# A change to a kernel

A Trainium2 kernel in raw Bass for eight cores. Each change is traced through the code before it is run; then its result is given, and at the end why.

## The reference

~~~python
import numpy as np
import jax
import jax.numpy as jnp
def _softmax(x, axis=-1):
    return jax.nn.softmax(x, axis=axis)
def _gelu(x):
    return jax.nn.gelu(x, approximate=True)
def _silu(x):
    return jax.nn.silu(x)
def _sigmoid(x):
    return jax.nn.sigmoid(x)
def _layernorm(x, axis=-1, eps=1e-5):
    m = jnp.mean(x, axis=axis, keepdims=True)
    v = jnp.var(x, axis=axis, keepdims=True)
    return (x - m) / jnp.sqrt(v + eps)
def _scatter_add(tgt, idx, src, axis=0):
    return tgt.at[idx].add(src)
def _segment_sum(src, seg, n):
    return jax.ops.segment_sum(src, seg, n)
kernel_name = 'mk_recurrent_d1_jaxref_1024_081333'
def setup_inputs(seed: int = 0):
    np.random.seed(seed)
    _w = jnp.asarray
    def _L0_attn_setup():
        import jax, jax.numpy as jnp
        import numpy as np
        D_MODEL = 1024
        D_STATE = 16
        D_CONV = 4
        EXPAND = 2
        D_INNER = D_MODEL * EXPAND
        BATCH = 4
        SEQ = 2048
        DT_MIN = 0.001
        key = jax.random.key(seed)
        ks = jax.random.split(key, 8)
        x = jax.random.normal(ks[0], (BATCH, SEQ, D_MODEL), dtype=jnp.float32)
        in_proj_w = jax.random.normal(ks[1], (2 * D_INNER, D_MODEL), jnp.float32) / np.sqrt(D_MODEL)
        in_proj_b = jnp.zeros((2 * D_INNER,), jnp.float32)
        conv_w = jax.random.normal(ks[2], (D_INNER, 1, D_CONV), jnp.float32) / np.sqrt(D_CONV)
        conv_b = jnp.zeros((D_INNER,), jnp.float32)
        A_log = -jnp.exp(jax.random.normal(ks[3], (D_INNER, D_STATE), jnp.float32) / np.sqrt(D_STATE))
        B_param = jax.random.normal(ks[4], (D_INNER, D_STATE), jnp.float32) / np.sqrt(D_STATE)
        C_param = jax.random.normal(ks[5], (D_INNER, D_STATE), jnp.float32) / np.sqrt(D_STATE)
        log_dt = jnp.full((D_INNER,), np.log(DT_MIN), jnp.float32)
        out_proj_w = jax.random.normal(ks[6], (D_MODEL, D_INNER), jnp.float32) / np.sqrt(D_INNER)
        out_proj_b = jnp.zeros((D_MODEL,), jnp.float32)
        return {'x': x, 'in_proj_w': in_proj_w, 'in_proj_b': in_proj_b, 'conv_w': conv_w, 'conv_b': conv_b, 'A_log': A_log, 'B_param': B_param, 'C_param': C_param, 'log_dt': log_dt, 'out_proj_w': out_proj_w, 'out_proj_b': out_proj_b}
    _L0_attn_in = _L0_attn_setup()
    def _L0_ffn_setup():
        import jax, jax.numpy as jnp
        import numpy as np
        DIM = 1024
        HIDDEN = 3072
        SCALE = 1.0 / 127.0
        def _dequant(w_int, dtype):
            return w_int.astype(dtype) * jnp.asarray(SCALE, dtype)
        key = jax.random.key(seed)
        k_x, k_g, k_u, k_d = jax.random.split(key, 4)
        x = jax.random.normal(k_x, (4, 2048, DIM), dtype=jnp.float32)
        w_gate = jax.random.randint(k_g, (HIDDEN, DIM), -127, 128, dtype=jnp.int32)
        w_up = jax.random.randint(k_u, (HIDDEN, DIM), -127, 128, dtype=jnp.int32)
        w_down = jax.random.randint(k_d, (DIM, HIDDEN), -127, 128, dtype=jnp.int32)
        return {'x': x, 'w_gate': w_gate, 'w_up': w_up, 'w_down': w_down}
    _L0_ffn_in = _L0_ffn_setup()
    _d = {
        "L0_attn_x": _L0_attn_in["x"],
        "L0_attn_in_proj_w": _L0_attn_in["in_proj_w"],
        "L0_attn_in_proj_b": _L0_attn_in["in_proj_b"],
        "L0_attn_conv_w": _L0_attn_in["conv_w"],
        "L0_attn_conv_b": _L0_attn_in["conv_b"],
        "L0_attn_A_log": _L0_attn_in["A_log"],
        "L0_attn_B_param": _L0_attn_in["B_param"],
        "L0_attn_C_param": _L0_attn_in["C_param"],
        "L0_attn_log_dt": _L0_attn_in["log_dt"],
        "L0_attn_out_proj_w": _L0_attn_in["out_proj_w"],
        "L0_attn_out_proj_b": _L0_attn_in["out_proj_b"],
        "L0_ffn_w_gate": _L0_ffn_in["w_gate"],
        "L0_ffn_w_up": _L0_ffn_in["w_up"],
        "L0_ffn_w_down": _L0_ffn_in["w_down"],
    }
    _x0 = _d["L0_attn_x"]
    _d["L0_attn_x"] = jax.random.normal(jax.random.fold_in(jax.random.key(seed), 1), (16, 2048, 1024), dtype=_x0.dtype)
    del _x0
    return _d
def reference(L0_attn_x, L0_attn_in_proj_w, L0_attn_in_proj_b, L0_attn_conv_w, L0_attn_conv_b, L0_attn_A_log, L0_attn_B_param, L0_attn_C_param, L0_attn_log_dt, L0_attn_out_proj_w, L0_attn_out_proj_b, L0_ffn_w_gate, L0_ffn_w_up, L0_ffn_w_down):
    def _L0_attn_ref(x, in_proj_w, in_proj_b, conv_w, conv_b, A_log, B_param, C_param, log_dt, out_proj_w, out_proj_b):
        import jax, jax.numpy as jnp
        import numpy as np
        D_MODEL = 1024
        D_STATE = 16
        D_CONV = 4
        EXPAND = 2
        D_INNER = D_MODEL * EXPAND
        BATCH = 4
        SEQ = 2048
        DT_MIN = 0.001
        silu = jax.nn.silu
        batch, seq_len, _ = x.shape
        xp = x @ in_proj_w.T + in_proj_b
        x1, x2 = jnp.split(xp, 2, axis=-1)
        u = jnp.transpose(x1, (0, 2, 1))
        u = jax.lax.conv_general_dilated(u, conv_w, window_strides=(1,), padding=[(D_CONV - 1, 0)], dimension_numbers=('NCH', 'OIH', 'NCH'), feature_group_count=D_INNER)
        u = u + conv_b[None, :, None]
        u = silu(jnp.transpose(u, (0, 2, 1)))
        dt = jnp.exp(log_dt)
        A = jnp.exp(A_log)
        dA = jnp.exp(dt[:, None] * A)
        dB = dt[:, None] * B_param
        def step(h, u_t):
            h = dA * h + dB * u_t[..., None]
            y = jnp.einsum('bdn,dn->bd', h, C_param)
            return (h, y)
        h0 = jnp.zeros((batch, D_INNER, D_STATE), x.dtype)
        _, ys = jax.lax.scan(step, h0, jnp.transpose(u, (1, 0, 2)))
        x_ssm = jnp.transpose(ys, (1, 0, 2))
        x_gated = x_ssm * silu(x2)
        return x_gated @ out_proj_w.T + out_proj_b
    def _L0_ffn_ref(x, w_gate, w_up, w_down):
        import jax, jax.numpy as jnp
        import numpy as np
        DIM = 1024
        HIDDEN = 3072
        SCALE = 1.0 / 127.0
        def _dequant(w_int, dtype):
            return w_int.astype(dtype) * jnp.asarray(SCALE, dtype)
        wg = _dequant(w_gate, x.dtype)
        wu = _dequant(w_up, x.dtype)
        wd = _dequant(w_down, x.dtype)
        gate = jnp.einsum('bsd,hd->bsh', x, wg)
        up = jnp.einsum('bsd,hd->bsh', x, wu)
        h = jax.nn.silu(gate) * up
        return jnp.einsum('bsh,dh->bsd', h, wd)
    x = L0_attn_x
    xn = _layernorm(x, axis=-1)
    s = _L0_attn_ref(xn, L0_attn_in_proj_w, L0_attn_in_proj_b, L0_attn_conv_w, L0_attn_conv_b, L0_attn_A_log, L0_attn_B_param, L0_attn_C_param, L0_attn_log_dt, L0_attn_out_proj_w, L0_attn_out_proj_b)
    g = _silu(_L0_ffn_ref(xn, L0_ffn_w_gate, L0_ffn_w_up, L0_ffn_w_down))
    x = x + s * g
    return x
~~~

## The kernel

This version passes the check below. Parts that the changes do not touch are left out, as marked.

~~~python
import numpy as np
import ml_dtypes
from contextlib import ExitStack
import concourse.bass as bass
import concourse.mybir as mybir
from concourse.bass_utils import run_bass_kernel_spmd
F32 = mybir.dt.float32
BF16 = mybir.dt.bfloat16
I32 = mybir.dt.int32
AF = mybir.ActivationFunctionType
ALU = mybir.AluOpType
B, S, D = 16, 2048, 1024
NCORES = 8
BPC = B // NCORES
DI = 2048
NST = 16
NI = DI // 128
NK = D // 128
HID = 3072
NH = HID // 128
L = 128
NC = BPC * S // L
TOK = BPC * S
NQ = TOK // 128
NP = TOK // 512
NB = TOK // 1024
EPS = 1e-5
QD = 1.0 / 127.0
NE = 24
PRK = 12
# ... lines 31 to 36 stand in the diff
XH = 4 + S
def fillers(i):
    x2 = [("x2", i, p) for p in range(NP)]
    if i + 2 < NI:
        x1 = [("x1", i + 2, p) for p in range(NP)]
    else:
        first = 2 * (i + 2 - NI)
        x1 = [(what, 1, mh, p) for mh in (first, first + 1) for what in ("gate", "up") for p in range(2)]
    return {(st, k): (x1 + x2)[2 * st + k] for st in range(8) for k in range(2)}
def gated_rest(nb):
    return range(4 if nb == 1 else 0, NH)
def first_gated():
    for p in range(2):
        for mh in range(2):
            yield ("gate", 0, mh, p)
            yield ("up", 0, mh, p)
    for mh in range(2, NH):
        for what in ("gate", "up"):
            for p in range(2):
                yield (what, 0, mh, p)
def gemm_order():
    for key in first_gated():
        yield key
    for p in range(NP):
        yield ("x1", 0, p)
    for tt in range(8):
        for half in range(2):
            yield ("f2", 0, tt, half)
    for p in range(NP):
        yield ("x1", 1, p)
    for i in range(NI):
        at = fillers(i)
        for st in range(8):
            for k in range(2):
                if (st, k) in at:
                    yield at[st, k]
    for nb in range(1, NB):
        for mh in gated_rest(nb):
            for p in range(2):
                yield ("gate", nb, mh, p)
            for p in range(2):
                yield ("up", nb, mh, p)
        for tt in range(8):
            for half in range(2):
                yield ("f2", nb, tt, half)
    for q in range(NQ):
        for half in range(2):
            yield ("e", q, half)
def ring_order():
    for q in range(NQ):
        yield ("xn", q)
    for k in range(8):
        yield ("conv", 0, k)
        if k >= 1:
            yield ("ut", 0, k - 1)
        if k == 5:
            yield ("wt", 0, 0)
            yield ("wt", 0, 1)
    yield ("ut", 0, 7)
    for k in range(2):
        yield ("s", 0, k)
# ... lines 98 to 112 stand in the diff
def slab_order():
    for mh in range(NH):
        yield ("gate", 0, mh)
        yield ("up", 0, mh)
    yield ("x1", 0)
    yield ("x1", 1)
    for i in range(NI):
        seen = set()
        for key in fillers(i).values():
            name = key[:2] if key[0] in ("x1", "x2") else key[:3]
            if name not in seen:
                seen.add(name)
                yield name
    for nb in range(1, NB):
        for mh in gated_rest(nb):
            yield ("gate", nb, mh)
            yield ("up", nb, mh)
def build_nc():
    nc = bass.Bass("TRN2", target_bir_lowering=False, detect_race_conditions=True)
    def dram_in(name, shape, dt):
        return nc.dram_tensor(name, shape, dt, kind="ExternalInput")
    x = dram_in("x", [BPC, S, D], F32)
    winr = dram_in("winr", [32, 128, 1024], F32)
    woutt = dram_in("woutt", [16, 128, 1024], F32)
    wgr = dram_in("wgr", [NH, 128, 1024], I32)
    wur = dram_in("wur", [NH, 128, 1024], I32)
    wdt = dram_in("wdt", [NH, 128, 1024], I32)
    bout = dram_in("bout", [1, 1024], F32)
    pack_dr = dram_in("pack", [128, sum(n for _, n in PACK)], F32)
    parm_dr = dram_in("parm", [128, sum(n for _, n in PARM)], F32)
# ... lines 143 to 149 stand in the diff
    x_rows = x.rearrange("b (k t) d -> t (b k) d", t=L)
    out_rows = out.rearrange("b (k t) d -> t (b k) d", t=L)
    with ExitStack() as es:
        def sem(name):
            return es.enter_context(nc.semaphore(name))
        def sbuf(scope, name, shape, dt):
            return scope.enter_context(nc.sbuf_tensor(name, shape, dt))
        def columns(tensor, table):
            at, lo = {}, 0
            for name, n in table:
                at[name] = tensor[:, lo:lo + n]
                lo += n
            return at
        pack = sbuf(es, "pack_sb", [128, sum(n for _, n in PACK)], F32)
        pbf = sbuf(es, "pbf_sb", [128, sum(n for _, n in PBF)], BF16)
        xnt = sbuf(es, "xnt", [128, NK * TOK], BF16)
        dal = sbuf(es, "dal", [128, 256], F32)
        cbm = sbuf(es, "cbm", [128, 512], F32)
        wt = sbuf(es, "wt", [128, 2048], BF16)
        wsl = sbuf(es, "wsl", [128, 4 * 1024], BF16)
# ... lines 170 to 176 left out
        parm = sbuf(ep, "parm_sb", [128, sum(n for _, n in PARM)], F32)
        dta = sbuf(ep, "dta", [128, 256], F32)
        e127 = sbuf(ep, "e127", [128, 256], F32)
        ed1 = sbuf(ep, "ed1", [128, 256], F32)
        tmp1 = sbuf(ep, "tmp1", [128, 256], F32)
        ep.close()
        eo = ExitStack()
        xo = sbuf(eo, "xo", [128, 3 * 1024], F32)
        eac = sbuf(eo, "eac", [128, 2 * 512], F32)
        eo.close()
        x1h = sbuf(es, "x1h", [128, 2 * BPC * XH], BF16)
        et = ExitStack()
        e_sb = sbuf(et, "e_sb", [128, 2 * 16 * NE], F32)
        f_sb = sbuf(et, "f_sb", [128, 256], F32)
        et.close()
        bob = sbuf(es, "bob", [128, 1024], F32)
        ea = ExitStack()
        sx2 = sbuf(ea, "sx2", [128, TOK], BF16)
        w_sb = sbuf(ea, "w_sb", [128, 2 * 2048], BF16)
        h_sb = sbuf(ea, "h_sb", [128, 2 * 1028], BF16)
# ... lines 197 to 203 stand in the diff
        yt = sbuf(ea, "yt", [128, TOK], BF16)
        ea.close()
        el = ExitStack()
        hid_low = sbuf(el, "hid_low", [128, PRK * 1024], BF16)
        pr = sbuf(el, "pr", [128, NI * 16 * NE], F32)
        wd_low = sbuf(el, "wd_low", [128, 4 * 1024], BF16)
        xin = sbuf(el, "xin", [128, 8 * 1024], F32)
        xnb = sbuf(el, "xnb", [128, 4 * 1024], BF16)
        el.close()
        eb = ExitStack()
        hid = sbuf(eb, "hid", [128, NH * 1024], BF16)
        wd = sbuf(eb, "wd", [128, NH * 1024], BF16)
        gst = sbuf(eb, "gst", [128, 4 * 512], BF16)
        eb.close()
        ps_g = [es.enter_context(nc.psum_tensor("ps_g%d" % k, [128, 512], F32)) for k in range(2)]
        ps_t = es.enter_context(nc.psum_tensor("ps_t", [128, 2048], F32))
        ps_y = [es.enter_context(nc.psum_tensor("ps_y%d" % k, [128, 512], F32)) for k in range(2)]
        pack_in = sem("pack_in")
        pbf_in = sem("pbf_in")
        parm_in = sem("parm_in")
# ... lines 224 to 230 left out
        zero_done = sem("zero_done")
# ... lines 232 to 237 left out
        act_evac = sem("act_evac")
# ... lines 239 to 248 left out
        x1_out = [sem("x1_out%d" % k) for k in range(2)]
        x1r_in = [sem("x1r_in%d" % k) for k in range(NRP)]
# ... lines 251 to 273 left out
        taker = {"x1": "act", "x2": "act", "gate": "act", "f2": "act", "up": "dve", "e": "dve"}
        taken = {}
        count = {"act": 0, "dve": 0}
        for key in order:
            count[taker[key[0]]] += 1
            taken[key] = count[taker[key[0]]]
        rtaken = {}
        for key in ring:
# ... lines 282 to 288 left out
        def wout(k):
            lo = TOK * (k // 2) + 1024 * (k % 2)
            return xnt[:, lo:lo + 1024]
        def xgc(s, k):
            lo = TOK * (k // 2) + 2048 + 1024 * (s % 3) + 512 * (k % 2)
            return wd[:, 512 * k:512 * (k + 1)] if s % 3 == 2 else xnt[:, lo:lo + 512]
# ... lines 295 to 308 left out
        def last_of_slab(key):
            if key[0] in ("x1", "x2"):
                return no[key + (NP - 1,)]
# ... lines 312 to 316 left out
        def x1_of(i):
            lo = BPC * XH * (i % 2)
            return x1h[:, lo:lo + BPC * XH]
        def e_of(i):
            lo = 16 * NE * (i % 2)
            return e_sb[:, lo:lo + 16 * NE].rearrange("p (g k) -> p g k", k=NE)
        def sync_program(e):
            def load_x(q):
                if q >= 8:
                    e.wait_ge(xn_done, q - 7)
                e.dma_start(out=xin[:, 1024 * (q % 8):1024 * (q % 8 + 1)],
                            in_=x_steps[:, 4 * q:4 * q + 4, :]).then_inc(x_in[q % 8], 16)
            def load_e(i):
                e.dma_start(out=e_sb[:, 16 * NE * (i % 2):16 * NE * (i % 2 + 1)],
                            in_=e_dr[:, 16 * NE * i:16 * NE * (i + 1)]).then_inc(e_in[i % 2], 16)
            e.dma_start(out=pack[:], in_=pack_dr[:, :]).then_inc(pack_in, 16)
            for q in range(4):
                load_x(q)
            e.dma_start(out=pbf[:], in_=pbf_dr[:, :]).then_inc(pbf_in, 16)
            for q in range(4, 8):
                load_x(q)
            e.dma_start(out=parm[:], in_=parm_dr[:, :]).then_inc(parm_in, 16)
            for q in range(8, NQ):
                load_x(q)
# ... lines 341 to 359 stand in the diff
                if i + 1 < NI:
                    for k in range(NRP, 8):
                        load_x1r(i + 1, k)
                if i + 2 < NI:
                    e.wait_ge(w_done, i + 1)
                    e.wait_ge(vm_done, 2 * (i + 1))
                    load_e(i + 2)
                if i >= 1:
# ... lines 368 to 373 stand in the diff
            e.dma_start(out=xg_dr[NI - 1], in_=yt[:]).then_inc(xg_out, 16)
            e.wait_ge(xg_out, 16 * NI)
            e.dma_start(out=bob[:], in_=bout[0:1, :].partition_broadcast(128)).then_inc(bob_in, 16)
            def load_xgc(s):
                if s >= 3:
                    e.wait_ge(gemm_done, no["e", 4 * (s - 3) + 3, 1] + 1)
                part = xg_dr[:, :, 512 * s:512 * (s + 1)]
                if s % 3 == 2:
                    to = wd[:, 0:512 * NI].rearrange("p (k t) -> p k t", k=NI)
                    for h in range(2):
                        e.dma_start(out=to[:, 8 * h:8 * h + 8, :],
                                    in_=part[8 * h:8 * h + 8].rearrange("k p t -> p k t")).then_inc(xgc_in[2], 16)
                else:
                    lo = 2048 + 1024 * (s % 3)
                    to = xnt[:, :].rearrange("p (k t) -> p k t", k=NK)
                    for h in range(2):
                        e.dma_start(out=to[:, :, lo + 512 * h:lo + 512 * (h + 1)],
                                    in_=part.rearrange("(k h) p t -> h p k t", h=2)[h]).then_inc(xgc_in[s % 3], 16)
            def load_xo(q):
                if q >= NXO:
# ... lines 394 to 419 left out
            for q in range(NQ):
# ... lines 421 to 424 left out
                if q % 4 == 3 and q // 4 + 3 < NP:
# ... lines 426 to 428 left out
        def gpsimd_program(e):
            def load_slab(w):
# ... lines 431 to 433 left out
                if key[0] == "x1":
                    src = winr[key[1]]
                elif key[0] == "x2":
                    src = winr[NI + key[1]]
                elif key[0] == "gate":
# ... lines 439 to 457 left out
            e.wait_ge(xg_out, 16 * NI)
# ... lines 459 to 462 left out
            for w in range(first + 4 + NH, len(slabs)):
                load_slab(w)
                k, r = divmod(w - third, 2)
                if r == 0 and 0 <= k < NI:
                    e.wait_ge(gemm_done, no["up", 1, NH - 1, 1] + 1)
                    e.dma_start(out=wout(k), in_=woutt[k]).then_inc(wo_in, 16)
        def tensor_program(e):
            def bank_free(key):
                r = no[key]
                if r >= 2:
                    prev = order[r - 2]
                    e.wait_ge(act_evac if taker[prev[0]] == "act" else dve_evac, taken[prev])
# ... lines 475 to 498 left out
            def gated(key):
# ... lines 500 to 502 left out
                for k in range(NK):
                    lo = TOK * k + 1024 * nb + 512 * p
                    ins = e.matmul(ps[:, :], w[:, 128 * k:128 * (k + 1)], xnt[:, lo:lo + 512],
                                   start=(k == 0), stop=(k == NK - 1))
                ins.then_inc(gemm_done, 1)
            def toeplitz(i, st):
                if 8 * i + st > 0:
                    e.wait_ge(tev_done, 8 * i + st)
                e.wait_ge(vm_done, 2 * i + 1 + st // 4)
                if st == 0:
                    e.wait_ge(w_done, i + 1)
                for g2 in range(2):
                    g = 2 * st + g2
                    for j in range(4):
                        rows = slice(32 * j, 32 * j + 32)
                        w0 = 2048 * (i % 2) + 128 * g
                        v0 = 256 * g
                        ins = e.matmul(ps_t[:, 512 * j + 256 * g2:512 * j + 256 * g2 + 256],
                                       w_sb[rows, w0:w0 + 128], vm[rows, v0:v0 + 256], start=True, stop=True)
                ins.then_inc(toep_done, 1)
            def conv(i, k):
                ps = ring_free(("conv", i, k))
                n = 8 * i + k
                e.wait_ge(x1r_in[n % NRP], 64 * (n // NRP + 1))
                if k == 0:
# ... lines 528 to 534 stand in the diff
            def u_transpose(i, k):
                ps = ring_free(("ut", i, k)).bitcast(BF16)
                e.wait_ge(ring_act, rtaken["conv", i, k])
                for c in range(4):
                    lo = 512 * (k % 2) + 128 * c
                    ins = e.transpose(ps[:, 128 * c:128 * (c + 1)], v_sb[:, lo:lo + 128], idm)
                ins.then_inc(ring_done, 1)
            def w_transpose(i, k):
                ps = ring_free(("wt", i, k)).bitcast(BF16)
                e.wait_ge(w_done, i + 1)
                for g8 in range(8):
                    lo = 2048 * (i % 2) + 128 * (8 * k + g8)
                    ins = e.transpose(ps[:, 128 * g8:128 * (g8 + 1)], w_sb[:, lo:lo + 128], idm)
                ins.then_inc(ring_done, 1)
            def states(i, h):
                ps = ring_free(("s", i, h))
                if h == 0:
                    e.wait_ge(ring_act, max(rtaken["ut", i, 7], rtaken["wt", i, 1]))
                for g8 in range(8):
                    g = 8 * h + g8
                    for j in range(4):
# ... lines 556 to 560 left out
            def outputs(i, st):
                ps = ring_free(("y", i, st))
                if st == 0:
                    e.wait_ge(scan_done, 2 * i + 2)
                    if i == 0:
                        e.wait_ge(zero_done, 5)
# ... lines 567 to 575 left out
                for s4 in range(4):
                    for j in range(4):
                        rows = slice(32 * j, 32 * j + 32)
                        u0 = TOK * (i % 2) + NC * (32 * j + 4 * st + s4)
                        t0 = 2048 * (st % 2) + 512 * j + 128 * s4
                        ins = e.matmul(ps[rows, 128 * s4:128 * (s4 + 1)], u_sb[:, u0:u0 + NC],
                                       tsb[:, t0:t0 + 128], start=False, stop=True, skip_group_check=True)
# ... lines 583 to 608 left out
            for p in range(NP):
                in_proj(("x1", 0, p))
            e.wait_ge(wd_in, 16 * NH)
            e.wait_ge(dve_evac, taken["up", 0, NH - 1, 1])
            for tt in range(8):
                for half in range(2):
                    down(0, tt, half)
            for p in range(4):
                in_proj(("x1", 1, p))
            for k in range(8):
                conv(0, k)
                if k >= 1:
                    u_transpose(0, k - 1)
                if k == 5:
                    w_transpose(0, 0)
                    w_transpose(0, 1)
                if k < 4:
                    in_proj(("x1", 1, 4 + k))
            u_transpose(0, 7)
            toeplitz(0, 0)
            states(0, 0)
            states(0, 1)
            for i in range(NI):
                at = fillers(i)
                more = i + 1 < NI
                for st in range(8):
# ... lines 635 to 654 stand in the diff
                    for what in ("gate", "up"):
                        for p in range(2):
                            gated((what, nb, mh, p))
                if nb == 1:
                    e.wait_ge(wd_in, 32 * NH)
                e.wait_ge(dve_evac, taken["up", nb, NH - 1, 1])
                for tt in range(8):
                    for half in range(2):
                        down(nb, tt, half)
            e.wait_ge(wo_in, 16 * NI)
            for q in range(NQ):
                s, r = divmod(q, 4)
                if r == 0:
                    e.wait_ge(xgc_in[s % 3], 32 * (s // 3 + 1))
                for half in range(2):
                    n = 2 * q + half
                    if n < 2:
                        e.wait_ge(ring_act, len(rtaken))
                    elif n < 4:
                        e.wait_ge(act_evac, taken["f2", NB - 1, 7, n - 2])
                    else:
                        e.wait_ge(dve_evac, taken["e", (n - 4) // 2, n % 2])
                    for k in range(NI):
                        ins = e.matmul(e_bank(n)[:, :], xgc(s, k)[:, 128 * r:128 * (r + 1)],
                                       wout(k)[:, 512 * half:512 * (half + 1)],
                                       start=(k == 0), stop=(k == NI - 1))
                    ins.then_inc(gemm_done, 1)
        def scalar_program(e):
            def take(key):
                e.wait_ge(gemm_done, no[key] + 1)
                return ps_g[no[key] % 2][:, :]
            def in_proj(key):
                what, i, p = key
# ... lines 688 to 702 stand in the diff
                    e.activation(sx2[:, 512 * p:512 * (p + 1)], ps, AF.Silu,
                                 bias=packed["b1s"][:, NI + i:NI + i + 1]).then_inc(act_evac, 1)
            def gate_evac(key):
                nb, mh, p = key[1:]
                ps = take(key)
                n = NH * nb + mh
                if n >= 2:
                    pb, pm = divmod(n - 2, NH)
                    e.wait_ge(dve_evac, taken["up", pb, pm, p])
                lo = 1024 * (n % 2) + 512 * p
                e.activation(gat[:, lo:lo + 512], ps, AF.Silu, scale=cns[:, 2:3]).then_inc(act_evac, 1)
            def conv_silu(i, k):
                e.wait_ge(ring_done, use["conv", i, k] + 1)
                n = 8 * i + k
                if n >= 2:
                    e.wait_ge(ring_done, use[("ut",) + divmod(n - 2, 8)] + 1)
                e.activation(v_sb[:, 512 * (k % 2):512 * (k % 2 + 1)], bank(("conv", i, k)), AF.Silu,
                             bias=packed["cbs"][:, i:i + 1]).then_inc(ring_act, 1)
            def u_evac(i, k):
                e.wait_ge(ring_done, use["ut", i, k] + 1)
                to = u_sb[:, TOK * (i % 2):TOK * (i % 2 + 1)].rearrange("p (d c) -> p d c", c=NC)[:, :, 4 * k:4 * k + 4]
                ps = bank(("ut", i, k)).bitcast(BF16)[:, 0:512]
                e.activation(to, ps.rearrange("p (c d) -> p d c", c=4), AF.Identity).then_inc(ring_act, 1)
            def wt_evac(i, k):
                e.wait_ge(ring_done, use["wt", i, k] + 1)
                e.activation(wt[:, 1024 * k:1024 * (k + 1)], bank(("wt", i, k)).bitcast(BF16),
                             AF.Identity).then_inc(ring_act, 1)
# ... lines 730 to 747 left out
            def e_piece(k):
                lo = 1536 * k
                e.wait_ge(pr_done, 2 * k + 2)
                e.activation(pr[:, lo:lo + 1536], pr[:, lo:lo + 1536], AF.Exp).then_inc(e_done, 1)
                e.wait_ge(e_done, k + 1)
                e.dma_start(out=e_dr[:, lo:lo + 1536], in_=pr[:, lo:lo + 1536]).then_inc(e_out, 16)
            def down_evac(nb, tt, half):
# ... lines 755 to 758 left out
                e.activation(gst[:, 512 * (k % 4):512 * (k % 4 + 1)], ps, AF.Silu,
                             scale=cns[:, 2:3]).then_inc(act_evac, 1)
                e.wait_ge(act_evac, taken["f2", nb, tt, half])
# ... lines 762 to 796 left out
                        e_piece(mh // 2 - 2)
            for p in range(NP):
                in_proj(("x1", 0, p))
            for tt in range(8):
                for half in range(2):
                    down_evac(0, tt, half)
            for p in range(4):
                in_proj(("x1", 1, p))
            for k in range(8):
                conv_silu(0, k)
                if k >= 1:
                    u_evac(0, k - 1)
                if k == 5:
                    wt_evac(0, 0)
                    wt_evac(0, 1)
                if k < 4:
                    in_proj(("x1", 1, 4 + k))
            u_evac(0, 7)
            for i in range(NI):
                at = fillers(i)
# ... lines 817 to 834 stand in the diff
                    for p in range(2):
                        gate_evac(("gate", nb, mh, p))
                if nb == 1:
                    e.wait_ge(xg_out, 16 * NI)
                for tt in range(8):
                    for half in range(2):
                        down_evac(nb, tt, half)
            for q in range(NQ):
                e.wait_ge(ex_done, 2 * (q + 1))
                for r in range(4):
                    e.dma_start(out=out_rows[4 * q + r], in_=xo_of(q)[32 * r:32 * r + 32, :]).then_inc(y_out[q % NXO], 16)
        def vector_program(e):
            def make_stk(i):
                if i >= 2:
                    e.wait_ge(ring_done, use["conv", i - 2, 7] + 1)
                to = stk[:, 128 * (i % 2):128 * (i % 2 + 1)].rearrange("p (g d) -> p g d", g=4)
                e.tensor_tensor(to, bfs["sel"].unsqueeze(1).broadcast_to([128, 4, 32]),
                                packed["wst"][:, 4 * i:4 * i + 4].unsqueeze(2).broadcast_to([128, 4, 32]),
                                ALU.mult).then_inc(stk_done, 1)
            def make_f(i):
# ... lines 855 to 861 left out
            def make_w(i):
# ... lines 863 to 865 left out
                lo = 2048 * (i % 2)
                e.tensor_tensor(w_sb[:, lo:lo + 2048].rearrange("p (g a b) -> p g a b", g=16, a=8),
# ... lines 868 to 870 left out
            def make_vm(i, h):
                if h == 0:
                    e.wait_ge(f_done, i + 1)
                if i >= 1:
                    e.wait_ge(ring_done, use["y", i - 1, 4 * h + 3] + 1)
                lo = 2048 * h
                e.tensor_tensor(vm[:, lo:lo + 2048].rearrange("p (g k b) -> p g k b", g=8, k=16),
                                f_sb[:, 128 * h:128 * (h + 1)].rearrange("p (g k) -> p g k", g=8).unsqueeze(3).broadcast_to([128, 8, 16, 16]),
                                e_of(i)[:, 8 * h:8 * h + 8, 8:NE].unsqueeze(2).broadcast_to([128, 8, 16, 16]),
                                ALU.mult).then_inc(vm_done, 1)
# ... lines 881 to 894 left out
            def scans(i):
                e.wait_ge(d0_done, i + 1)
                if i >= 2:
                    e.wait_ge(ring_done, use["y", i - 2, 7] + 1)
                for h in range(2):
                    e.wait_ge(ring_done, use["s", i, h] + 1)
                    lo = 1028 * (i % 2) + 1 + 512 * h
                    e.tensor_tensor_scan(h_sb[:, lo:lo + 512], bank(("s", i, h)), d0[:, 512 * h:512 * (h + 1)],
                                         0.0, ALU.add, ALU.mult).then_inc(scan_done, 1)
            def y_transpose(i):
                e.wait_ge(ring_act, rtaken["y", i, 7])
                if i >= 1:
                    e.wait_ge(xg_out, 16 * i)
                else:
                    for k in range(4):
                        e.wait_ge(g_out[k], 64)
                e.transpose(yt[:], y_sb[:, TOK * (i % 2):TOK * (i % 2 + 1)]).then_inc(ytr_done, 1)
            def hid_evac(key):
                nb, mh, p = key[1:]
                n = NH * nb + mh
                e.wait_ge(gemm_done, no[key] + 1)
                e.wait_ge(act_evac, taken["gate", nb, mh, p])
# ... lines 917 to 923 stand in the diff
                e.scalar_tensor_tensor(hid_of(nb, mh)[:, 512 * p:512 * (p + 1)],
                                       ps_g[no[key] % 2][:, :], cns[:, 2:3], gat[:, lo:lo + 512],
                                       ALU.mult, ALU.mult).then_inc(dve_evac, 1)
            def gating(i):
                e.wait_ge(ytr_done, i + 1)
                e.wait_ge(act_evac, taken["x2", i, NP - 1])
                e.tensor_tensor(yt[:], yt[:], sx2[:], ALU.mult).then_inc(gate_done, 1)
            def make_dta():
                e.wait_ge(exp_done, 2)
                e.tensor_tensor(dta[:], tmp1[:], ed1[:], ALU.mult).then_inc(dta_done, 1)
            def make_pr(k):
                if k == 0:
                    e.wait_ge(pack_in, 16)
                    e.wait_ge(dta_done, 1)
                e.tensor_tensor(pr[:, 768 * k:768 * (k + 1)].rearrange("p (k n) -> p k n", n=NE),
                                dta[:, 32 * k:32 * k + 32].unsqueeze(2).broadcast_to([128, 32, NE]),
                                packed["ktab"].unsqueeze(1).broadcast_to([128, 32, NE]), ALU.mult).then_inc(pr_done, 1)
            def make_cb():
                e.wait_ge(parm_in, 16)
                e.tensor_tensor(par["b1p"], par["b1p"], par["c1p"], ALU.mult).then_inc(cb_done, 1)
# ... lines 944 to 994 left out
            for mh in range(2, NH):
# ... lines 996 to 1008 left out
                if mh == 14:
                    e.wait_ge(pbf_in, 16)
                    make_stk(0)
                    make_stk(1)
                    e.wait_ge(cb_done, 5)
                    for s in range(2):
                        e.memset(x1h[:, 2 * XH * s:2 * XH * (s + 1)].rearrange("p (b s) -> p b s", b=2)[:, :, 0:4],
                                 0.0).then_inc(zero_done, 1)
            make_f(0)
            e.wait_ge(gemm_done, no["f2", 0, 7, 1] + 1)
            make_w(0)
            make_vm(0, 0)
            e.memset(d0[:], 0.0).then_inc(zero_done, 1)
            for s in range(2):
                e.memset(h_sb[:, 1028 * s:1028 * s + 1], 0.0).then_inc(zero_done, 1)
            e.wait_ge(zero_done, 5)
            make_d0(0)
            toep_evac(0, 0)
            scans(0)
            for i in range(NI):
                at = fillers(i)
                more = i + 1 < NI
# ... lines 1031 to 1053 stand in the diff
                            hid_evac(at[st, k])
            for nb in range(1, NB):
                for mh in gated_rest(nb):
                    for p in range(2):
                        hid_evac(("up", nb, mh, p))
                    if nb == 1 and mh == 4:
                        y_transpose(NI - 1)
                    if nb == 1 and mh == 5:
                        gating(NI - 1)
            e.wait_ge(bob_in, 16)
            for q in range(NQ):
                for half in range(2):
                    n = 2 * q + half
                    t = eac[:, 512 * half:512 * (half + 1)]
                    cols = slice(512 * half, 512 * (half + 1))
                    e.wait_ge(gemm_done, no["e", q, half] + 1)
                    if n >= 2:
                        e.wait_ge(ex_done, n - 1)
                    e.tensor_tensor(t, e_bank(n)[:, :], bob[:, cols], ALU.add).then_inc(dve_evac, 1)
                    e.wait_ge(dve_evac, taken["e", q, half])
# ... lines 1074 to 1085 left out
def kernel(L0_attn_x, L0_attn_in_proj_w, L0_attn_in_proj_b, L0_attn_conv_w,
# ... lines 1087 to 1134 left out
    for c in range(NCORES):
        in_maps.append({"x": np.ascontiguousarray(x[BPC * c:BPC * (c + 1)]), **maps})
# ... lines 1137 to 1139 left out
~~~

## The check

Each version is built for the chip and then run in the instruction-level simulator with its race detector on. The run must end, and the outputs must be finite and agree with the reference within bounds. A version can fail by a data race, a semaphore race, a deadlock, NaN or inf, wrong values, a read of memory that it has not written, or a refusal by the build. The simulator fills memory that was never written with NaN and refuses most reads of bytes that still belong to an earlier tile.

## Change 1, to the kernel above

~~~diff
--- before.py
+++ after.py
@@ -31,6 +31,7 @@
 NXO = 7
 NGI = 6
 NRP = 5
+XU = 516
 PACK = (("b1s", 32), ("wst", 64), ("cbs", 16), ("cns", 8), ("ktab", NE))
 PARM = (("al1", 256), ("ld1", 256), ("b1p", 256), ("c1p", 256))
 PBF = (("idbs", 128), ("tmask", 128), ("sel", 32))
@@ -98,15 +99,18 @@
     for i in range(NI):
         for st in range(8):
             if i + 1 < NI:
-                if st < 4:
-                    yield ("conv", i + 1, 2 * st)
-                    yield ("conv", i + 1, 2 * st + 1)
-                    yield ("ut", i + 1, 2 * st)
-                    yield ("ut", i + 1, 2 * st + 1)
-                elif st == 5:
+                if st == 0:
+                    yield ("conv", i + 1, 0)
+                    yield ("conv", i + 1, 1)
+                    yield ("ut", i + 1, 0)
+                    yield ("ut", i + 1, 1)
+                elif st < 7:
+                    yield ("conv", i + 1, st + 1)
+                    yield ("ut", i + 1, st + 1)
+                if st == 5:
                     yield ("wt", i + 1, 0)
                     yield ("wt", i + 1, 1)
-                elif st == 6:
+                if st == 7:
                     yield ("s", i + 1, 0)
                     yield ("s", i + 1, 1)
             yield ("y", i, st)
@@ -143,7 +147,7 @@
     pbf_dr = dram_in("pbf", [128, sum(n for _, n in PBF)], BF16)
     out = nc.dram_tensor("out", [BPC, S, D], F32, kind="ExternalOutput")
     e_dr = nc.dram_tensor("e_dr", [128, NI * 16 * NE], F32, kind="Internal")
-    x1_dr = nc.dram_tensor("x1_dr", [NI, 128, BPC * XH], BF16, kind="Internal")
+    x1_dr = nc.dram_tensor("x1_dr", [NI, 32, 8, 4, XU], BF16, kind="Internal")
     xg_dr = nc.dram_tensor("xg_dr", [NI, 128, TOK], BF16, kind="Internal")
     g_dr = nc.dram_tensor("g_dr", [NQ, 128, 1024], BF16, kind="Internal")
     x_steps = x.rearrange("b (k t) d -> (b k) t d", t=L)
@@ -197,7 +201,7 @@
         d0 = sbuf(ea, "d0", [128, 1024], F32)
         tsb = sbuf(ea, "tsb", [128, 2 * 2048], BF16)
         u_sb = sbuf(ea, "u_sb", [128, 2 * TOK], BF16)
-        x1r = sbuf(ea, "x1r", [128, NRP * 2048], BF16)
+        x1r = sbuf(ea, "x1r", [128, NRP * 4 * XU], BF16)
         v_sb = sbuf(ea, "v_sb", [128, 2 * 512], BF16)
         vm = sbuf(ea, "vm", [128, 4096], BF16)
         y_sb = sbuf(ea, "y_sb", [128, 2 * TOK], BF16)
@@ -341,19 +345,27 @@
             e.wait_ge(e_out, 64)
             load_e(0)
             load_e(1)
+            def store_x1(i):
+                e.wait_ge(zero_done, 2)
+                e.wait_ge(act_evac, taken["x1", i, NP - 1])
+                for k in range(8):
+                    lo = XH * (k // 4) + 512 * (k % 4) + 1
+                    e.dma_start(out=x1_dr[i, :, k, :, 0:XU - 1].rearrange("d g t -> g d t"),
+                                in_=x1_of(i)[:, lo:lo + XU - 1]).then_inc(x1_out[i % 2], 16)
             def load_x1r(i, k):
                 n = 8 * i + k
-                e.wait_ge(x1_out[i % 2], 16 * (i // 2 + 1))
+                e.wait_ge(x1_out[i % 2], 128 * (i // 2 + 1))
                 if n >= NRP:
                     e.wait_ge(ring_done, use[("conv",) + divmod(n - NRP, 8)] + 1)
-                lo = 2048 * (n % NRP)
+                lo = 4 * XU * (n % NRP)
                 for tap in range(4):
-                    t0 = XH * (k // 4) + 512 * (k % 4) + 1 + tap
-                    e.dma_start(out=x1r[32 * tap:32 * tap + 32, lo:lo + 2048].rearrange("p (g t) -> p g t", g=4),
-                                in_=x1_dr[i, :, t0:t0 + 512].rearrange("(g d) t -> d g t", g=4)).then_inc(x1r_in[n % NRP], 16)
+                    e.dma_start(out=x1r[32 * tap:32 * tap + 32, lo:lo + 4 * XU - 4],
+                                in_=x1_dr[i, :, k].rearrange("d g t -> d (g t)")[:, tap:tap + 4 * XU - 4]).then_inc(x1r_in[n % NRP], 16)
+            store_x1(0)
             e.wait_ge(gemm_done, no["f2", 0, 7, 1] + 1)
             for k in range(8):
                 load_x1r(0, k)
+            store_x1(1)
             for k in range(NRP):
                 load_x1r(1, k)
             for i in range(NI):
@@ -368,6 +380,7 @@
                     e.wait_ge(gate_done, i)
                     e.dma_start(out=xg_dr[i - 1], in_=yt[:]).then_inc(xg_out, 16)
                 if i + 2 < NI:
+                    store_x1(i + 2)
                     for k in range(NRP):
                         load_x1r(i + 2, k)
             e.wait_ge(gate_done, NI)
@@ -528,7 +541,7 @@
                     e.wait_ge(stk_done, i + 1)
                 for g in range(4):
                     s0 = 128 * (i % 2) + 32 * g
-                    r0 = 2048 * (n % NRP) + 512 * g
+                    r0 = XU * (4 * (n % NRP) + g)
                     ins = e.matmul(ps[32 * g:32 * g + 32, :], stk[:, s0:s0 + 32], x1r[:, r0:r0 + 512],
                                    start=True, stop=True)
                 ins.then_inc(ring_done, 1)
@@ -635,20 +648,24 @@
                     if more or st < 7:
                         toeplitz(*next_toep(i, st))
                     for k in range(2):
-                        if more and st < 4:
-                            conv(i + 1, 2 * st + k)
-                            if k == 1:
-                                u_transpose(i + 1, 2 * st)
-                        elif more and st == 5:
-                            w_transpose(i + 1, k)
-                        elif more and st == 6:
+                        if more and k == 0 and st < 7:
+                            conv(i + 1, st + 1 if st else 0)
+                        if more and k == 1 and st == 0:
+                            conv(i + 1, 1)
+                        if more and k == 1 and st < 7:
+                            u_transpose(i + 1, st + 1 if st else 0)
+                        if more and k == 1 and st == 5:
+                            w_transpose(i + 1, 0)
+                        if more and st == 7:
                             states(i + 1, k)
                         if at[st, k][0] in ("x1", "x2"):
                             in_proj(at[st, k])
                         else:
                             gated(at[st, k])
-                    if more and st < 4:
-                        u_transpose(i + 1, 2 * st + 1)
+                    if more and st == 0:
+                        u_transpose(i + 1, 1)
+                    if more and st == 5:
+                        w_transpose(i + 1, 1)
                     outputs(i, st)
             for nb in range(1, NB):
                 for mh in gated_rest(nb):
@@ -688,15 +705,11 @@
                 ps = take(key)
                 if what == "x1":
                     if i >= 2 and p == 0:
-                        e.wait_ge(x1_out[i % 2], 16 * (i // 2))
+                        e.wait_ge(x1_out[i % 2], 128 * (i // 2))
                     to = x1_of(i).rearrange("p (b s) -> p b s", b=BPC)[:, :, 4:XH]
                     to = to.rearrange("p b (c t) -> p b c t", t=L)[:, :, :, 16 * p:16 * (p + 1)]
                     e.activation(to, ps.rearrange("p (t b c) -> p b c t", t=16, b=BPC), AF.Identity,
                                  bias=packed["b1s"][:, i:i + 1]).then_inc(act_evac, 1)
-                    if p == NP - 1:
-                        e.wait_ge(zero_done, 2)
-                        e.wait_ge(act_evac, taken[key])
-                        e.dma_start(out=x1_dr[i], in_=x1_of(i)).then_inc(x1_out[i % 2], 16)
                 else:
                     if i >= 1:
                         e.wait_ge(gate_done, i)
@@ -817,18 +830,22 @@
                 more = i + 1 < NI
                 for st in range(8):
                     for k in range(2):
-                        if more and st < 4:
-                            conv_silu(i + 1, 2 * st + k)
-                            if k == 1:
-                                u_evac(i + 1, 2 * st)
-                        elif more and st == 5:
-                            wt_evac(i + 1, k)
+                        if more and k == 0 and st < 7:
+                            conv_silu(i + 1, st + 1 if st else 0)
+                        if more and k == 1 and st == 0:
+                            conv_silu(i + 1, 1)
+                        if more and k == 1 and st < 7:
+                            u_evac(i + 1, st + 1 if st else 0)
+                        if more and k == 1 and st == 5:
+                            wt_evac(i + 1, 0)
                         if at[st, k][0] in ("x1", "x2"):
                             in_proj(at[st, k])
                         elif at[st, k][0] == "gate":
                             gate_evac(at[st, k])
-                    if more and st < 4:
-                        u_evac(i + 1, 2 * st + 1)
+                    if more and st == 0:
+                        u_evac(i + 1, 1)
+                    if more and st == 5:
+                        wt_evac(i + 1, 1)
                     y_evac(i, st)
             for nb in range(1, NB):
                 for mh in gated_rest(nb):
@@ -917,7 +934,7 @@
                 if n == PRK and p == 0:
                     e.wait_ge(e_out, 64)
                 if n == NH and p == 0:
-                    e.wait_ge(x1_out[0], 16 * (NI // 2))
+                    e.wait_ge(x1_out[0], 128 * (NI // 2))
                 if n == NH + 4 and p == 0:
                     e.wait_ge(ring_done, use["y", NI - 1, 7] + 1)
                 lo = 1024 * (n % 2) + 512 * p
@@ -1031,23 +1048,23 @@
                 for st in range(8):
                     if more or st < 7:
                         toep_evac(*next_toep(i, st))
-                    if st == 0 and i >= 1:
+                    if st == 0:
+                        make_vm(i, 1)
+                    if st == 1 and i >= 1:
                         y_transpose(i - 1)
-                    if st == 1:
-                        make_vm(i, 1)
-                    if st == 2 and i >= 1:
+                    if st == 3 and i >= 1:
                         gating(i - 1)
                     if more:
-                        if st == 3:
+                        if st == 2:
                             make_f(i + 1)
+                        if st == 4:
                             make_w(i + 1)
-                        if st == 4:
+                        if st == 5:
                             make_vm(i + 1, 0)
-                        if st == 5:
                             make_d0(i + 1)
-                            if i + 2 < NI:
-                                make_stk(i + 2)
-                        if st == 6:
+                        if st == 6 and i + 2 < NI:
+                            make_stk(i + 2)
+                        if st == 7:
                             scans(i + 1)
                     for k in range(2):
                         if at[st, k][0] == "up":
~~~

### Trace

1. The hunks in order.
- `XU = 516` is added.
- `ring_order`: conv and ut keys of i+1 spread over st 0..6, "s" keys move to st 7.
- `x1_dr` becomes `[NI, 32, 8, 4, XU]`.
- `x1r` grows to `NRP * 4 * XU` columns.
- sync: new `store_x1` (8 DMAs, `x1_out`), `load_x1r` with new ranges and wait 128, calls `store_x1(0)`, `store_x1(1)`.
- sync loop: `store_x1(i + 2)`.
- tensor `conv`: `r0 = XU * (4 * slot + g)`.
- tensor loop reordered.
- scalar `in_proj`: wait 128; the store block leaves.
- scalar loop reordered.
- `hid_evac`: wait 128.
- vector loop: `make_vm`, `make_f`, `make_w`, `make_stk`, `y_transpose`, `gating`, `scans` move.

2. The bytes of `x1_dr` that are written. `out=x1_dr[i, :, k, :, 0:XU - 1]` writes t = 0..514 for each (d, g). Element t = 515 of each group of 516 is not named. The scalar store is removed, and no other printed line writes `x1_dr`, which is `kind="Internal"`.

3. The bytes of `x1_dr` that are read. The source is `x1_dr[i, :, k].rearrange("d g t -> d (g t)")[:, tap:tap + 4 * XU - 4]`: flat index 516g + t, 2060 elements from `tap`. Tap 0 reads 0..2059, tap 3 reads 3..2062. The unwritten elements sit at flat 515, 1031, 1547 and 2063. Does a load cross them? Every tap covers 515, 1031 and 1547; only 2063 lies outside. So `load_x1r(0, 0)` with tap 0 already reads three never-written DRAM elements per row d. This holds for every i and k on every schedule.

4. Where those elements land. In the slot, column = flat - tap: 515 - tap for g = 0, which is 515, 514, 513, 512. The matmul reads `x1r[:, r0:r0 + 512]`, slot columns 516g..516g+511. For g = 0 that ends at 511; for g = 1 it covers 516..1027 and the pad lands at 1028..1031; for g = 2 it covers 1032..1543 against 1544..1547; g = 3 covers 1548..2059, all loaded. The pad values reach no matmul. Never-written memory is stated to be filled with NaN, and the stated refusal concerns bytes of an earlier tile. The printed lines show a DMA that copies unwritten DRAM bytes and no arithmetic on them. The check still lists a read of unwritten memory as a failure.

5. Values. The store takes `x1_of(i)[:, lo:lo + 515]` with lo = 2052(k//4) + 512(k%4) + 1. For k = 0 that is 1..515, for k = 3 1537..2051, for k = 7 3589..4103, inside 4104. The matmul sees t = tap..tap+511, source column lo + tap + t', equal to the old `t0`. Column 0..3 of each batch is the memset covered by `zero_done, 2`; the rest comes from `in_proj`. The old partition split was "(g d)", partition 32g + d.

6. Shape of the store. The destination after `"d g t -> g d t"` is [4, 32, 515]; the source is [128, 515]. The element order agrees with partition 32g + d and the counts match (65920). The shapes differ in rank, and whether `dma_start` accepts that the Trainium skill does not say. The odd starts are multiples of 2 bytes, which the Trainium skill, "SBUF — State Buffer", gives as the alignment rule for bf16.

7. `x1_out` counts. Eight DMAs of 16 give 128 per store. `load_x1r(0, k)` waits 128 on `x1_out[0]`, i = 2 waits 256, i = 15 waits 1024 on `x1_out[1]`. Scalar at i = 2, p = 0 waits 128, which is store 0 complete, before it overwrites slot 0 of `x1h`. `store_x1(i + 2)` waits for `act_evac` of x1 i+2, which followed that wait, so two stores never overlap on one semaphore. `hid_evac` waits 128 × 8 = 1024 for stores 0, 2, ..., 14. All are full totals.

8. Ring order against the programs. Tensor at st 0: conv 0, conv 1, ut 0, ut 1, y. St 1..6: conv st+1, ut st+1. St 5: conv 6, ut 6, wt 0, wt 1, y. St 7: s 0, s 1, y. The ring and the scalar loop give the same sequence. `v_sb` reuse: `conv_silu` waits for ut n-2, issued earlier.

9. Deadlock at the start of sync. `store_x1(0)` waits for ("x1", 0, 7), which needs no later sync load. The loads (0, 5..7) wait for conv(0, 0..2), which come after `in_proj(("x1", 1, 0..3))`. `store_x1(1)` waits for ("x1", 1, 7), issued after conv(0, 3), whose load is already out. No cycle forms.

10. Deadlock in the loop. Loads (i+1, 5..7) wait for conv(i+1, 0..2) at st 0 and 1. `load_e` waits for `w_done` i + 1, which `make_w(i)` gave before this iteration, and `vm_done` 2(i+1) at st 0. The `xg_dr` store waits for `gating(i - 1)` at st 3. `store_x1(i + 2)` waits for x1 at st 3. The loads (i+2, 0..4) wait for convs (i+1, 3..7), by st 6. Scalar x2 at st 4 waits `gate_done` from vector st 3. `toeplitz(i, 4)` is issued at tensor st 3 if `next_toep` looks one ahead and needs `make_vm(i, 1)` from st 0; `toeplitz(i + 1, 0)` at st 7 needs st 5. `make_vm(i + 1, 0)` waits for y(i, 3). `scans(i + 1)` follows tensor st 7. Each wait points backward; `next_toep` and `ring_free` are left out.

11. Moved vector writes. `make_vm(0, 1)` at st 0 follows the ring of `toep_evac` and the `f2` wait. `make_f(i + 1)` at st 2 overwrites `f_sb` after `make_vm(i, 1)` at st 0; its waits are left out. `make_d0(i + 1)` overwrites `d0` after `scans(i)`; its waits are left out too. `make_stk(i + 2)` waits for conv(i, 7), long done. `make_w(i + 1)` overwrites the slot of i-1, lines left out. `u_evac(i + 1, k)` only moves later. The order of these writes relative to their readers on the vector queue is unchanged.

12. Space. `x1r` grows by 5 × 16 × 2 = 160 bytes per partition; the total cannot be formed. The shift moves later `ea` tensors by 160 bytes, mostly over `wd`; the wait on `xg_out` covers its second load as printed.

13. Weighing. Counts, orders and values close. The one certain defect is step 3: every `load_x1r` reads column 515 of `x1_dr`, which `0:XU - 1` leaves unwritten. Step 4 shows that it reaches no output, so a pass stays plausible if the copy of NaN fill is tolerated. The rank mismatch of step 6 is only a possible refusal. The forecast is a failure at the first `load_x1r(0, 0)` as a read of unwritten memory.

Verdict before the run: it reads memory that it has not written, or goes out of bounds (chance of passing: 42 in 100).

### Result

The version produced NaN or inf.

~~~text
NonfiniteError: x1_dr has 96 nan elements, 0.14563106796116504%
~~~

## Trying a fix

Step 3 found it. The message's ratio gives 96 / 0.0014563 = 65920 = 32 × 2060 elements, one tap's source of `x1_dr`; 96 = 32 × 3 are flat 515, 1031 and 1547, left unwritten by `0:XU - 1`. Every element of each group must be stored, keeping one flat run per row.

~~~diff
--- before.py
+++ after.py
@@ -350,7 +350,7 @@
                 e.wait_ge(act_evac, taken["x1", i, NP - 1])
                 for k in range(8):
-                    lo = XH * (k // 4) + 512 * (k % 4) + 1
-                    e.dma_start(out=x1_dr[i, :, k, :, 0:XU - 1].rearrange("d g t -> g d t"),
-                                in_=x1_of(i)[:, lo:lo + XU - 1]).then_inc(x1_out[i % 2], 16)
+                    lo = XH * (k // 4) + 512 * (k % 4)
+                    e.dma_start(out=x1_dr[i, :, k, :, 0:XU].rearrange("d g t -> g d t"),
+                                in_=x1_of(i)[:, lo:lo + XU]).then_inc(x1_out[i % 2], 16)
             def load_x1r(i, k):
                 n = 8 * i + k
@@ -361,5 +361,5 @@
                 for tap in range(4):
                     e.dma_start(out=x1r[32 * tap:32 * tap + 32, lo:lo + 4 * XU - 4],
-                                in_=x1_dr[i, :, k].rearrange("d g t -> d (g t)")[:, tap:tap + 4 * XU - 4]).then_inc(x1r_in[n % NRP], 16)
+                                in_=x1_dr[i, :, k].rearrange("d g t -> d (g t)")[:, tap + 1:tap + 1 + 4 * XU - 4]).then_inc(x1r_in[n % NRP], 16)
             store_x1(0)
             e.wait_ge(gemm_done, no["f2", 0, 7, 1] + 1)
~~~

The store now takes 516 real columns from one column earlier; for k = 7 these are 3588..4103, inside 4104, and column 0 of each batch is covered by the memset. Loads start at `tap + 1`, so tap 3 reads 4..2063, the last written element, and each matmul sees the same source columns as before. Counts and space stay. The risk is a fault hidden in the moved schedule, where some waits are left out; a pass is likely. Chance of passing: 84 in 100.

The patched version passed the check.

The run confirms that no unwritten element is read; the patched version was not run on a chip. The patch removes the reads of unwritten elements, adds no wait and keeps the flat load; each stored group grows from 515 to 516 elements. By the code every matmul reads the same values in both versions, so the patch changes no result and only quiets the check. "Every element of each group must be stored" is too strong: for g = 3, t = 515 lies at flat 2063, which no load of the failing version reads.

## Why change 1 failed

The deciding rule comes from the message: NaN in a DMA's source stops the run even if nothing computes on it. Before the change the kernel stored all of `x1_of(i)` into `x1_dr[i]`, so there was no gap. By the code only the checker objects, since the pad lands outside every `x1r[:, r0:r0 + 512]`; the failing version was not run on a chip.

The trace in hindsight. Step 3 decided it and holds. Step 13 expected the report as a read of unwritten memory; the run reported the same read as `NonfiniteError`. The result settles the doubt of steps 4 and 13: copying the NaN fill is not tolerated. The runs also settle step 6: the `"d g t -> g d t"` store is accepted, and the patched version keeps it. Steps 10 and 11 rested on left-out lines (`next_toep`, `ring_free`, the waits of `make_f`, `make_d0`, `make_w`); the patched version keeps that ordering and passes. Step 11 is wrong that `u_evac(i + 1, k)` "only moves later": the calls for k = 0 and 1 keep their place, and the call for k = 2 now comes before `conv_silu(i + 1, 3)`, which it used to follow. This has no part in the failure.

To carry over. When a scratch DRAM tensor gets a padded row and the load flattens several rows into one run, list the elements the store leaves out and check whether the load's range crosses them. In the simulator such a copy of a float tensor stops with a NaN error even when no instruction consumes those columns.
